# A change to a kernel

A Trainium2 kernel in raw Bass. Each change is traced through the code before it is run; then its result is given, and at the end why.

## The inputs

From the reference program:

~~~python
kernel_name = 'mk_gnn_resnorm_d1_gnn_r16_0762b3'
~~~

The reference program's inputs, by name, type and shape:

~~~text
x: float32 [512, 768]
src: int32 [16896]
dst: int32 [16896]
L0_gnn_W1: float32 [768, 6144]
L0_gnn_a_src1: float32 [8, 768]
L0_gnn_a_dst1: float32 [8, 768]
L0_gnn_b1: float32 [6144]
L0_gnn_W2: float32 [6144, 768]
L0_gnn_a_src2: float32 [1, 768]
L0_gnn_a_dst2: float32 [1, 768]
L0_gnn_b2: float32 [768]
~~~

## The kernel

This version passes the check below. Parts that the changes do not touch are left out, as marked.

~~~python
import concourse.bass as bass
from concourse import mybir
from contextlib import ExitStack
def gat_resnorm_kernel(nc, x, xT, src, dst, W1, as1, ad1, b1c, W2, as2, ad2, b2, out):
    f32, f32r, bf16 = mybir.dt.float32, mybir.dt.float32r, mybir.dt.bfloat16
    i32, u16, f16 = mybir.dt.int32, mybir.dt.uint16, mybir.dt.float16
    ALU, ACT = mybir.AluOpType, mybir.ActivationFunctionType
    N, D, H, E = 512, 768, 8, 16896
    NT, FT = N // 128, D // 128
    HALF = D // 2
    EJ = E // 128
    GROUPS = [27, 27, 26, 26, 26]
    STARTS = [sum(GROUPS[:g]) for g in range(len(GROUPS) + 1)]
    OHR = 11
    FIELD = 4096
    SLOPE, EPS, LN_EPS, BIG = 0.2, 1e-16, 1e-5, 1e30
# ... lines 17 to 24 stand in the diff
    for h in range(EARLY, H):
        LOADS += [("w2", h - 1, k) for k in range(FT)]
        LOADS += [("w1", h + 1, k) for k in range(FT) if h + 1 < H]
    LOADS += [("w2", H - 1, k) for k in range(FT)]
# ... lines 29 to 42 stand in the diff
    with ctx:
        def sem(name):
            return ctx.enter_context(nc.semaphore(name))
        def sb(name, shape, dt, where=ctx):
            return where.enter_context(nc.sbuf_tensor(name, shape, dt))
        xTh = sb("xTh", [128, FT, N], f32r)
        xTl = sb("xTl", [128, FT, N], f32r)
# ... lines 50 to 52 left out
        Mk = sb("Mk", [128, NT, N], bf16)
        Wr = sb("Wr", [128, NR, D], f32)
        W2h = sb("W2h", [128, N2, D], f32r)
        W2l = sb("W2l", [128, N2, D], f32r)
        h32 = sb("h32", [128, 2, D], f32)
        hh = sb("hh", [128, NT, D], f32r)
        with ExitStack() as c5:
            xin = sb("xin", [128, FT, N], f32, c5)
# ... lines 61 to 66 stand in the diff
        asd = sb("asd", [128, 2, 2, NT], f32)
        amx = sb("amx", [128, NT], f32)
# ... lines 69 to 72 left out
        junk = sb("junk", [128, D], bf16)
        with ExitStack() as c1:
            W1h = sb("W1h", [128, FT, D], f32r, c1)
            W1l = sb("W1l", [128, FT, D], f32r, c1)
# ... lines 77 to 104 left out
        L = sb("L", [128, NT, N], f32)
        Ph = sb("Ph", [128, NT, N], f32r)
        Pl = sb("Pl", [128, NT, N], f32r)
        y2 = sb("y2", [128, N], f32)
        gh = sb("gh", [128, FT, N], f32r)
        gl = sb("gl", [128, FT, N], f32r)
        ys = [L[:, 0, :], L[:, 1, :], y2[:, :]]
# ... lines 112 to 118 stand in the diff
        hs = nc.dram_tensor("h_rows", (2, NT, 128, D), f32, kind="Internal").ap()
        def Ocols(t):
            return [(O[t][:, 0:512], 0, 512), (O[4 + t // 2][:, 256 * (t % 2):256 * (t % 2) + 256], 512, 768)]
# ... lines 122 to 124 left out
                  [(2, *Ocols(2)[1]), (3, *Ocols(3)[1])], [(2, *Ocols(2)[0])], [(3, *Ocols(3)[0])]]
        outv = out.rearrange("(t p) f -> p t f", p=128)
# ... lines 127 to 133 stand in the diff
        s_ohd, s_ohsd, s_ds, s_ohsa, s_hist = (sem(n) for n in ("s_ohd", "s_ohsd", "s_ds", "s_ohsa", "s_hist"))
        s_ji, s_CT, s_CTt, s_mk = (sem(n) for n in ("s_ji", "s_CT", "s_CTt", "s_mk"))
        s_xh, s_xl, s_w1h, s_w1l, s_w2h, s_w2l = (sem(n) for n in ("s_xh", "s_xl", "s_w1h", "s_w1l", "s_w2h", "s_w2l"))
# ... lines 137 to 143 stand in the diff
        s_res, s_st, s_mv, s_sq, s_rs, s_nm, s_fin = (sem(n) for n in ("s_res", "s_st", "s_mv", "s_sq", "s_rs", "s_nm", "s_fin"))
        def oh_value(j):
            return (s_ohsa, ACT_J.index(j) + 1) if on_act(j) else (s_ohsd, DVE_J.index(j) + 1)
# ... lines 147 to 149 left out
            return s_Pl, 2 + 4 * (h - 1) + t + 1
        def Pl_tail(part, t):
# ... lines 152 to 161 stand in the diff
                return s_h32, 8 * h + n + 1
            if kind == "as":
                return s_amx, NT * h + NT
            if kind == "r2":
                return s_L, NT * (h + n) + NT
# ... lines 167 to 173 stand in the diff
        def sync_program(e):
            e.dma_start(si[:, :], src.rearrange("(p j) -> p j", p=128)).then_inc(s_src, 16)
            e.dma_start(di[:, :], dst.rearrange("(p j) -> p j", p=128)).then_inc(s_dst, 16)
            def load_raw(kind, h, k):
                n = LOAD_AT[kind, h, k]
                if n >= NR:
                    was, wh, wk = LOADS[n - NR]
                    if was == "w1":
                        e.wait_ge(s_w1l, FT * wh + wk + 1)
                    else:
                        e.wait_ge(s_w2l, FT * wh + wk + 1)
                if kind == "w1":
                    e.dma_start(Wr[:, n % NR, :], W1[128 * k:128 * k + 128, D * h:D * h + D]).then_inc(s_wr[n % NR], 16)
                else:
                    e.dma_start(Wr[:, n % NR, :], W2[D * h + 128 * k:D * h + 128 * k + 128, :]).then_inc(s_wr[n % NR], 16)
            def load_abc(h):
                if h > 1:
                    e.wait_ge(s_asd, 8 * (h - 2) + 8)
                for i, a in enumerate((as1, ad1)):
                    e.dma_start(abc[:, h % 2, i, :], a[h:h + 1, :].broadcast_to([128, D])).then_inc(s_abc[2 * (h % 2) + i], 16)
# ... lines 194 to 204 stand in the diff
                    load_raw("w1", 0, k)
                else:
                    e.dma_start(Wx[:, :], W1[128 * k:128 * k + 128, 0:D]).then_inc(s_wx, 16)
            load_abc(0)
            e.dma_start(b1s[:, :], b1c).then_inc(s_b1, 16)
            load_abc(1)
# ... lines 211 to 245 stand in the diff
                for k in range(FT):
                    load_raw("w2", h - 1, k)
# ... lines 248 to 266 left out
        def scalar_program(e):
            def one_hot(j):
# ... lines 269 to 279 left out
            def evict(g):
                e.wait_ge(s_hist, 2 * STARTS[g + 1])
                if g > 1:
                    e.wait_ge(s_CT, 2 * (g - 1))
                for b in range(2):
                    e.mul(ji[:, g % 2, b, :], O[2 * (g % 2) + b][:, :], 65536.0 / FIELD).then_inc(s_ji, 1)
            def high_x(k):
# ... lines 287 to 296 stand in the diff
                else:
                    n, v = raw_slot("w1", h, k)
                    e.wait_ge(s_wr[n], v)
                    e.copy(w1_tile(h, k)[0], Wr[:, n, :]).then_inc(s_w1h, 1)
            def high_w2(h, k):
                n, v = raw_slot("w2", h, k)
                m = FT * h + k
                if m >= N2:
                    e.wait_ge(s_C, m - N2 + 1)
                else:
                    e.wait_ge(s_B, 16)
                e.wait_ge(s_wr[n], v)
                e.copy(W2h[:, m % N2, :], Wr[:, n, :]).then_inc(s_w2h, 1)
# ... lines 310 to 331 stand in the diff
            def scores(h, n, lo, hi, b2k, free, bc, between=None):
                d0, d1 = 128 * lo, 128 * hi
                for u in range(NT + 2):
                    if between:
                        between(u)
                    if u < NT:
# ... lines 338 to 342 left out
                        e.activation(L[:, u, d0:d1], b2k[:, d0:d1], ACT.Identity, bias=as02[:, u:u + 1], scale=1.0).then_inc(s_L, 1)
                    if 1 <= u <= NT:
                        e.wait_ge(s_lk, NT * n + u)
                        e.activation(L[:, u - 1, d0:d1], L[:, u - 1, d0:d1], ACT.Exp).then_inc(s_exp, 1)
                    if u >= 2:
                        e.wait_ge(s_P, NT * n + u - 1)
# ... lines 349 to 360 stand in the diff
                    e.wait_ge(s_b1, 16)
                e.wait_ge(s_y, m + 1)
                if c > 1:
                    e.wait_ge(s_g, m - 1)
                e.activation(exs[c % 2], ys[c % NY], ACT.Exp, bias=b1s[:, m:m + 1], scale=1.0).then_inc(s_ex, 1)
            def high_g(h, c):
                m = FT * h + c
                e.wait_ge(s_g, m + 1)
                if h:
                    e.wait_ge(s_C, m - FT + 1)
                e.copy(gh[:, c, :], ys[c % NY]).then_inc(s_gh, 1)
            e.wait_ge(s_cst, 2)
            e.activation(as02[:, 0:1], idn[:, 0:1], ACT.Abs)
# ... lines 374 to 444 stand in the diff
                            evict_B(h, t, c)
                        high_h(h, t)
# ... lines 447 to 449 left out
                    high_w2(h - 1, 5)
                    scores(h, h, 0, NT, ring_bank("r2", h, 0), (gl_value(h - 1, FT - 1), (s_g, FT * h)), 3 * h + 2)
# ... lines 452 to 472 stand in the diff
                e.wait_ge(s_C, 45 + 3)
                e.copy(res[:, t, 512:768], Ocols(t)[1][0]).then_inc(s_h32, 1)
                e.wait_ge(s_C, 45 + 3 * (t + 1) + 3)
                e.copy(res[:, t, 0:512], Ocols(t)[0][0]).then_inc(s_h32, 1)
                if t == 0:
                    e.wait_ge(s_A, FT * H)
# ... lines 479 to 501 left out
        def vector_program(e):
            def one_hot(j):
                r = j % OHR
                if j == 0:
                    e.wait_ge(s_iof, 1)
                    e.wait_ge(s_key, 4)
                if j >= OHR:
                    e.wait_ge(s_hist, 2 * (j - OHR) + 2)
                e.tensor_scalar(ohd[:, r, :], iof[:, :], df[:, j:j + 1], None, ALU.is_equal).then_inc(s_ohd, 1)
                if not on_act(j):
                    e.tensor_scalar(ohs[:, r, :], iof[:, 0:256], uf[:, j:j + 1], wf[:, j:j + 1], ALU.is_equal, ALU.mult).then_inc(s_ohsd, 1)
            def accumulate(g):
                e.wait_ge(s_ji, 2 * g + 2)
                for f in range(2):
                    part, to = jp[:, g % 2, :, :, f], cv[:, f, :, :]
                    if g == 0:
                        e.tensor_scalar(to, part, 1.0 if f else FIELD / 65536.0, None, ALU.mult).then_inc(s_CT, 1)
                    else:
                        e.wait_ge(s_CT, 2 * g + f - 1)
                        e.scalar_tensor_tensor(
                            out=to, in0=part, scalar=1.0 if f else FIELD / 65536.0, in1=to, op0=ALU.mult, op1=ALU.add).then_inc(s_CT, 1)
            def low_x(k):
                e.wait_ge(s_xh, k + 1)
                e.tensor_tensor(xTl[:, k, :], xin[:, k, :], xTh[:, k, :].bitcast(f32), ALU.subtract).then_inc(s_xl, 1)
            def low_w1(h, k):
                raw = Wx[:, :] if h == 0 and k == FT - 1 else Wr[:, raw_slot("w1", h, k)[0], :]
                hi, lo = w1_tile(h, k)
                e.wait_ge(s_w1h, FT * h + k + 1)
                e.tensor_tensor(lo, raw, hi.bitcast(f32), ALU.subtract).then_inc(s_w1l, 1)
# ... lines 531 to 536 stand in the diff
                        out=(junk2 if h == H and i else junk)[:, :], in0=get, in1=a_ap[:, i, :], op0=ALU.mult, op1=ALU.add,
                        scale=1.0, scalar=0.0, accum_out=asd[:, h % 2, i, t:t + 1]).then_inc(s_asd, 1)
            def wait_abc(h):
                for i in range(2):
# ... lines 541 to 547 stand in the diff
                n = 2 * h if h < H else 2 * H + lo
# ... lines 549 to 560 stand in the diff
                e.wait_ge(s_zm, n // 2 + 1)
                e.scalar_tensor_tensor(
                    out=mc[:, lo:hi], in0=zm[:, lo:hi], scalar=SLOPE, in1=zm[:, lo:hi], op0=ALU.mult, op1=ALU.max).then_inc(s_mc, 1)
                e.wait_ge(s_mc, n // 2 + 1)
                e.tensor_tensor(r12[:, 0, lo:hi], ad, mc[:, lo:hi], ALU.subtract).then_inc(s_r12, 1)
                e.scalar_tensor_tensor(
                    out=r12[:, 1, lo:hi], in0=ad, scalar=SLOPE, in1=mc[:, lo:hi], op0=ALU.mult, op1=ALU.subtract).then_inc(s_r12, 1)
            def scores(h, n, lo, hi, b1k, bc):
                d0, d1 = 128 * lo, 128 * hi
                for u in range(NT + 1):
# ... lines 571 to 577 left out
                    if u >= 1:
# ... lines 579 to 583 left out
                        if h == 0 and u in (2, 4):
                            e.wait_ge(s_P, u)
                            e.tensor_tensor((y2, rb)[u // 2 - 1][:, :], L[:, u - 2, :], L[:, u - 1, :], ALU.add).then_inc(s_sd, 1)
# ... lines 587 to 600 stand in the diff
                if c == 0:
                    e.wait_ge(s_rb, h + 1)
                e.tensor_tensor(ys[c % NY], ring_bank("A", h, c)[:, :], rb[:, :], ALU.mult).then_inc(s_y, 1)
# ... lines 604 to 620 left out
            e.tensor_scalar(up[:, :], si[:, :], 256.0, 1.0, ALU.is_ge, ALU.mult).then_inc(s_key, 1)
# ... lines 622 to 674 stand in the diff
                            wait_abc(h)
# ... lines 676 to 697 stand in the diff
                        low_g(h, c - 2)
# ... lines 699 to 781 left out
        def gpsimd_program(e):
            def low_w1(h, k):
                n, _ = raw_slot("w1", h, k)
                e.wait_ge(s_w1h, FT * h + k + 1)
                e.tensor_tensor(W1l[:, k, :], Wr[:, n, :], W1h[:, k, :].bitcast(f32), ALU.subtract).then_inc(s_w1l, 1)
            def low_w2(h, k):
                n, _ = raw_slot("w2", h, k)
                m = FT * h + k
                e.wait_ge(s_w2h, m + 1)
                e.tensor_tensor(W2l[:, m % N2, :], Wr[:, n, :], W2h[:, m % N2, :].bitcast(f32), ALU.subtract).then_inc(s_w2l, 1)
# ... lines 792 to 794 left out
            def sums_P(n, d0, d1, low):
                for i, (a, b) in enumerate(((0, 1), (2, 3), (0, 2))):
# ... lines 797 to 801 left out
                    e.tensor_tensor(L[:, a, d0:d1], L[:, a, d0:d1], L[:, b, d0:d1], ALU.add).then_inc(s_sm, 1)
            e.iota(ioi[:, :], pattern=[[1, N]], base=0, channel_multiplier=0).then_inc(s_io, 1)
            e.memset(idn[:, :], 0.0).then_inc(s_cst, 1)
            e.wait_ge(s_cst, 1)
            e.affine_select(
                out=idn[:, :], in_=idn[:, :], compare_op=ALU.not_equal, fill=1.0, base=0,
# ... lines 808 to 830 stand in the diff
                    low_P(h, t, 0, N)
                sums_P(h - 1, 0, N, lambda t, h=h: Pl_value(h, t))
# ... lines 833 to 847 left out
        def tensor_program(e):
            def take(*use):
                if use not in OWN:
                    n = RING_AT[use]
                    if n > 1:
                        e.wait_ge(*released(RING[n - 2]))
                return ring_bank(*use)
            def half_B(h, t, c, bank, between=None):
                for f in range(FT):
# ... lines 857 to 862 left out
                    xs, ws = slice(128 * t, 128 * t + 128), slice(HALF * c, HALF * c + HALF)
# ... lines 864 to 872 left out
            def count_block(j):
                g = max(i for i in range(len(GROUPS)) if STARTS[i] <= j)
                r = j % OHR
                if j == STARTS[g] and g > 1:
                    e.wait_ge(s_ji, 2 * (g - 2) + 2)
                e.wait_ge(s_ohd, j + 1)
                e.wait_ge(*oh_value(j))
                for q in range(2):
                    e.matmul(O[2 * (g % 2) + q][:, :], ohs[:, r, 128 * q:128 * q + 128], ohd[:, r, :],
                             start=j == STARTS[g], stop=j == STARTS[g + 1] - 1).then_inc(s_hist, 1)
# ... lines 883 to 886 left out
            def sources(h, ready):
                bank = take("as", h, 0)
                e.wait_ge(s_asd, ready)
                broadcast(bank, asd[:, h % 2, 0, :], range(NT))
            def targets(h, lo, hi, banks, ready):
                e.wait_ge(s_r12, ready)
                for i, bank in zip((1, 0), banks):
                    if bank is None:
                        bank = take(("r1", "r2")[i], h, 1 if h == H else 0)
# ... lines 896 to 905 stand in the diff
                    cs = slice(128 * c, 128 * c + 128)
                    if c == 0:
                        e.wait_ge(s_hh, NT * h + t + 1)
# ... lines 909 to 912 left out
                    e.matmul(bank[:, :], hh[:, t, cs], Pl[:, t, :], start=False, stop=False)
# ... lines 914 to 919 stand in the diff
                q = m % N2
                for p, (ga, wa) in enumerate(((gh, W2h), (gh, W2l), (gl, W2h))):
# ... lines 922 to 926 left out
                    else:
                        e.wait_ge(*gl_value(h, c))
# ... lines 929 to 946 stand in the diff
                    for d in range(NT):
                        for s in range(NT):
# ... lines 949 to 972 stand in the diff
                    stage_A(h, c)
# ... lines 974 to 982 left out
            def stage_D(d, t, i):
                ob, lo, hi = D_pieces(d)[i]
                ds, n = slice(128 * d, 128 * d + 128), H + d // 2
# ... lines 986 to 1002 left out
            def tail_denominators(part):
                bank = take("tail", part, 0)
# ... lines 1005 to 1049 left out
~~~

## The check

Each version is built for the chip and then run in the instruction-level simulator with its race detector on. The run must end, and the outputs must be finite and agree with the reference within bounds. A version can fail by a data race, a semaphore race, a deadlock, NaN or inf, wrong values, a read of memory that it has not written, or a refusal by the build. The simulator fills memory that was never written with NaN and refuses most reads of bytes that still belong to an earlier tile.

## Change 1, to the kernel above

~~~diff
--- before.py
+++ after.py
@@ -17,8 +17,9 @@
     NR, N2, NY, LASTC = 5, 4, 3, 3
     EV, DE = 4, 12
     EARLY = 3
-    X_AT = [11 + 7 * k for k in range(6)]
-    B_AT = [48 + 4 * i for i in range(8)] + [83 + 5 * i for i in range(8)]
+    FIRST = 6
+    B_AT = [18, 30, 42, 54, 72, 86, 100, 114]
+    B_OF = [(0, n) for n in range(4, 8)] + [(1, n) for n in range(4)]
     LOADS = [("w1", 0, k) for k in range(FT - 1)]
     LOADS += [("w1", h, k) for h in (1, 2) for k in range(FT)] + [("w2", 0, k) for k in range(FT)]
     LOADS += [("w1", 3, k) for k in range(FT)] + [("w2", 1, k) for k in range(FT)]
@@ -29,14 +30,17 @@
     LOAD_AT = {key: i for i, key in enumerate(LOADS)}
     def raw_slot(*key):
         return LOAD_AT[key] % NR, 16 * (LOAD_AT[key] // NR + 1)
-    RING = [("B", h, n) for h in range(EARLY) for n in range(8)] + [("A", 0, 4), ("A", 0, 5)]
-    for h in range(1, H):
-        RING += [("B", h, n) for n in range(8) if h >= EARLY]
+    RING = [("B", 0, n) for n in (0, 1, 4, 5, 6, 7)] + [("B", 1, n) for n in range(8)] + [("B", 2, n) for n in range(4)]
+    RING += [("A", 0, 4), ("A", 0, 5)] + [("B", 2, n) for n in range(4, 8)]
+    RING += [("as", 2, 0), ("den", 1, 0)] + [("A", 1, c) for c in range(FT)]
+    RING += [("r2", 2, 0), ("r1", 2, 0), ("den", 2, 0)] + [("A", 2, c) for c in range(FT)]
+    for h in range(EARLY, H):
+        RING += [("B", h, n) for n in range(8)]
         RING += [("as", h, 0), ("r2", h, 0), ("r1", h, 0), ("den", h, 0)] + [("A", h, c) for c in range(FT)]
     RING += [("as", H, 0), ("r2", H, 1), ("r1", H, 1), ("tail", 0, 0), ("tail", 1, 0)]
     RING_AT = {use: i for i, use in enumerate(RING)}
     def on_act(j):
-        return j % 8 in ((2, 6) if j < 52 else (2, 4, 7))
+        return j == 1 or j >= 14 and j % 16 in (1, 3, 5, 8, 10, 12, 14)
     ACT_J = [j for j in range(EJ) if on_act(j)]
     DVE_J = [j for j in range(EJ) if not on_act(j)]
     ctx = ExitStack()
@@ -61,6 +65,7 @@
         hl = sb("hl", [128, NT, D], f32r)
         abc = sb("abc", [128, 2, 2, D], f32)
         rb = sb("rb", [128, N], f32)
+        dcl = sb("dcl", [128, NT], f32)
         idn = sb("idn", [128, 128], f32)
         oner = sb("oner", [128, 2], f32r)
         b1s = sb("b1s", [128, H * FT], f32)
@@ -112,7 +117,8 @@
         exs = [L[:, 2, :], L[:, 3, :]]
         O = [ctx.enter_context(nc.psum_tensor(f"O{i}", [128, 512], f32)) for i in range(6)]
         R = [ctx.enter_context(nc.psum_tensor(f"R{i}", [128, 512], f32)) for i in range(2)]
-        OWN = {("as", 0, 0): O[4], ("r2", 0, 0): O[0], ("r1", 0, 0): O[1], ("den", 0, 0): O[5],
+        OWN = {("B", 0, 2): O[4], ("B", 0, 3): O[5], ("as", 0, 0): O[4], ("as", 1, 0): O[5], ("den", 0, 0): O[4],
+               ("r2", 0, 0): O[0], ("r1", 0, 0): O[1], ("r2", 1, 0): O[2], ("r1", 1, 0): O[3],
                ("A", 0, 0): O[2], ("A", 0, 1): O[3], ("A", 0, 2): O[0], ("A", 0, 3): O[1]}
         def ring_bank(*use):
             return OWN[use] if use in OWN else R[RING_AT[use] % 2]
@@ -127,7 +133,7 @@
         s_src, s_dst, s_b1, s_out = sem("s_src"), sem("s_dst"), sem("s_b1"), sem("s_out")
         s_wr = [sem(f"s_wr{i}") for i in range(NR)]
         s_xin, s_wx = [sem(f"s_xin{k}") for k in range(FT)], sem("s_wx")
-        s_sto, s_rel = [sem("s_sto0"), sem("s_sto1")], [sem("s_rel0"), sem("s_rel1")]
+        s_sto, s_rel = [sem("s_sto0"), sem("s_sto1")], [sem(f"s_rel{t}") for t in range(NT)]
         s_abc = [sem(f"s_abc{i}") for i in range(4)]
         s_xr, s_b2, s_a2 = sem("s_xr"), sem("s_b2"), [sem("s_a20"), sem("s_a21")]
         s_io, s_cst, s_eps, s_iof, s_key, s_nu = (sem(n) for n in ("s_io", "s_cst", "s_eps", "s_iof", "s_key", "s_nu"))
@@ -137,7 +143,7 @@
         s_B, s_h32, s_hh, s_hl, s_asd = (sem(n) for n in ("s_B", "s_h32", "s_hh", "s_hl", "s_asd"))
         s_as02, s_bc, s_amx, s_zm, s_mc, s_r12 = (sem(n) for n in ("s_as02", "s_bc", "s_amx", "s_zm", "s_mc", "s_r12"))
         s_L, s_lk, s_exp, s_P, s_Ph, s_Pl, s_Pd = (sem(n) for n in ("s_L", "s_lk", "s_exp", "s_P", "s_Ph", "s_Pl", "s_Pd"))
-        s_sm, s_sd, s_smh, s_sml, s_den, s_rb0, s_rb = (sem(n) for n in ("s_sm", "s_sd", "s_smh", "s_sml", "s_den", "s_rb0", "s_rb"))
+        s_sm, s_sd, s_den, s_rb0, s_rc, s_rt, s_rb = (sem(n) for n in ("s_sm", "s_sd", "s_den", "s_rb0", "s_rc", "s_rt", "s_rb"))
         s_A, s_y, s_ex, s_em, s_g, s_gh, s_gl, s_C = (
             sem(n) for n in ("s_A", "s_y", "s_ex", "s_em", "s_g", "s_gh", "s_gl", "s_C"))
         s_xb, s_hl8, s_prt, s_D, s_dn0, s_dn = (sem(n) for n in ("s_xb", "s_hl8", "s_prt", "s_D", "s_dn0", "s_dn"))
@@ -152,10 +158,14 @@
             return (s_Pd, 2 + 2 * part + t // 2 + 1) if t % 2 else (s_Pl, 30 + 2 * part + t // 2 + 1)
         def gl_value(h, c):
             return s_gl, FT * h + c + 1
-        def sum_value(h):
-            return (s_sm, 3 * h) if h else (s_sd, 3)
+        glr = gl[:, :, :].rearrange("p c n -> p (c n)")
         def w1_tile(h, k):
-            return (W2h[:, k, :], W2l[:, k, :]) if h == 1 and k < N2 else (W1h[:, k, :], W1l[:, k, :])
+            if h != 1:
+                return W1h[:, k, :], W1l[:, k, :]
+            if k < N2:
+                return W2h[:, k, :], W2l[:, k, :]
+            n = 2 * (k - N2)
+            return glr[:, D * n:D * n + D], glr[:, D * n + D:D * n + 2 * D]
         def released(use):
             kind, h, n = use
             if kind == "B":
@@ -167,7 +177,7 @@
             if kind == "r1":
                 return s_lk, NT * (h + n) + NT
             if kind == "den":
-                return s_rb0, h + 1
+                return s_rb, h + 1
             if kind == "A":
                 return s_y, FT * h + n + 1
             return s_dn0, h + 1
@@ -194,11 +204,11 @@
             def store_h(h, t):
                 e.wait_ge(s_h32, 8 * h + 2 * t + 2)
                 e.dma_start(hs[h - 1, t, :, :], h32[:, t % 2, :]).then_inc(s_sto[t % 2], 16)
-            def reload_h(h, t):
-                e.wait_ge(s_sto[t % 2], 64)
-                if h > 1 or t > 1:
-                    e.wait_ge(s_hl, NT * h + t - 1)
-                e.dma_start(h32[:, t % 2, :], hs[h - 1, t, :, :]).then_inc(s_rel[t % 2], 16)
+            def reload_h(h):
+                e.wait_ge(s_A, FT * h)
+                for t in range(NT):
+                    e.wait_ge(s_sto[t % 2], 32 * (h - 1) + 16 * (t // 2 + 1))
+                    e.dma_start(hl[:, t, :].bitcast(f32), hs[h - 1, t, :, :]).then_inc(s_rel[t], 16)
             for k in range(FT):
                 e.dma_start(xin[:, k, :], xT[128 * k:128 * k + 128, :]).then_inc(s_xin[k], 16)
                 if k < FT - 1:
@@ -211,35 +221,32 @@
             for h in (1, 2):
                 for k in range(FT):
                     load_raw("w1", h, k)
+            load_abc(2)
+            load_raw("w2", 0, 0)
+            load_raw("w2", 0, 1)
             store_h(1, 0)
-            for k in range(3):
+            for k in range(2, 5):
                 load_raw("w2", 0, k)
-            for t in range(1, NT):
-                store_h(1, t)
-            load_abc(2)
-            load_raw("w2", 0, 3)
-            load_raw("w2", 0, 4)
+            store_h(1, 1)
+            store_h(1, 2)
+            store_h(1, 3)
             store_h(2, 0)
             load_raw("w2", 0, 5)
             load_raw("w1", 3, 0)
+            load_raw("w1", 3, 1)
             store_h(2, 1)
-            load_raw("w1", 3, 1)
+            load_raw("w1", 3, 2)
+            reload_h(1)
             store_h(2, 2)
             store_h(2, 3)
-            reload_h(1, 0)
-            reload_h(1, 1)
-            load_raw("w1", 3, 2)
-            reload_h(1, 2)
-            reload_h(1, 3)
             for k in range(3, FT):
                 load_raw("w1", 3, k)
-            reload_h(2, 0)
-            reload_h(2, 1)
-            for k in range(FT):
+            load_abc(3)
+            for k in range(4):
                 load_raw("w2", 1, k)
-            load_abc(3)
-            reload_h(2, 2)
-            reload_h(2, 3)
+            reload_h(2)
+            for k in range(4, FT):
+                load_raw("w2", 1, k)
             for h in range(EARLY, H):
                 if h + 1 < H:
                     load_abc(h + 1)
@@ -287,10 +294,8 @@
                 e.wait_ge(s_xin[k], 16)
                 e.copy(xTh[:, k, :], xin[:, k, :]).then_inc(s_xh, 1)
             def high_w1(h, k):
-                if h == 1 and k >= N2 or h == 2 and k < N2:
-                    e.wait_ge(s_B, 8)
-                elif h > 1:
-                    e.wait_ge(s_B, 8 * h)
+                if h > 1:
+                    e.wait_ge(s_B, 8 if h == 2 else 8 * h)
                 if h == 0 and k == FT - 1:
                     e.wait_ge(s_wx, 16)
                     e.copy(w1_tile(h, k)[0], Wx[:, :]).then_inc(s_w1h, 1)
@@ -310,22 +315,22 @@
             def evict_B(h, t, c):
                 if c == 0 and (h or t > 1):
                     m = NT * h + t - 2
-                    if m < NT or h >= EARLY:
+                    if m < NT or h > EARLY or h == EARLY and t > 1:
                         e.wait_ge(s_hl, m + 1)
                     else:
                         e.wait_ge(s_sto[t % 2], 16 * ((m - NT) // 2 + 1))
-                        if m < 2 * NT:
-                            e.wait_ge(s_asd, 2 * m + 2)
+                        e.wait_ge(s_asd, 2 * m + 2)
                 e.wait_ge(s_B, 8 * h + 2 * t + c + 1)
                 e.copy(h32[:, t % 2, HALF * c:HALF * c + HALF], ring_bank("B", h, 2 * t + c)[:, 0:HALF]).then_inc(s_h32, 1)
             def high_h(h, t):
                 if h and t == 0:
                     e.wait_ge(s_A, FT * h)
                 if 0 < h < EARLY:
-                    e.wait_ge(s_rel[t % 2], 32 * (h - 1) + 16 * (t // 2 + 1))
+                    e.wait_ge(s_rel[t], 16 * h)
+                    e.copy(hh[:, t, :], hl[:, t, :].bitcast(f32)).then_inc(s_hh, 1)
                 else:
                     e.wait_ge(s_h32, 8 * h + 2 * t + 2)
-                e.copy(hh[:, t, :], h32[:, t % 2, :]).then_inc(s_hh, 1)
+                    e.copy(hh[:, t, :], h32[:, t % 2, :]).then_inc(s_hh, 1)
             def scaled_as(h, ready):
                 e.wait_ge(s_asd, ready)
                 e.mul(as02[:, :], asd[:, h % 2, 0, :], SLOPE).then_inc(s_as02, 1)
@@ -349,12 +354,11 @@
                         if u == 2 and h:
                             e.wait_ge(s_A, FT * h)
                         e.copy(Ph[:, u - 2, d0:d1], L[:, u - 2, d0:d1]).then_inc(s_Ph, 1)
-            def high_sum(h):
-                s, v = sum_value(h)
-                e.wait_ge(s, v)
+            def reciprocals(h):
+                e.wait_ge(s_rt, h + 1)
                 if h:
-                    e.wait_ge(s_C, FT * (h - 1) + 1)
-                e.copy(gh[:, 0, :], L[:, 0, :] if h else y2[:, :]).then_inc(s_smh, 1)
+                    e.wait_ge(s_y, FT * h)
+                e.copy(rb[:, :], ring_bank("den", h, 0)[:, :]).then_inc(s_rb, 1)
             def exp_y(h, c):
                 m = FT * h + c
                 if m == 0:
@@ -374,71 +378,65 @@
             e.wait_ge(s_key, 4)
             e.mul(nuf[:, :], uf[:, :], -1.0).then_inc(s_nu, 1)
             e.mul(nwf[:, :], wf[:, :], -1.0).then_inc(s_nu, 1)
-            for j in range(OHR):
-                if on_act(j):
-                    one_hot(j)
             for j in range(EJ):
-                if j in X_AT:
-                    high_x(X_AT.index(j))
-                    high_w1(0, X_AT.index(j))
-                if j - 1 in B_AT:
-                    h, n = divmod(B_AT.index(j - 1), 8)
+                if FIRST <= j < FIRST + FT:
+                    high_x(j - FIRST)
+                    high_w1(0, j - FIRST)
+                if j == 23:
+                    for t in range(2):
+                        evict_B(0, t, 0)
+                        evict_B(0, t, 1)
+                        high_h(0, t)
+                if j - OHR - 1 in B_AT:
+                    h, n = B_OF[B_AT.index(j - OHR - 1)]
                     evict_B(h, n // 2, n % 2)
                     if h == 0 and n % 2:
                         high_h(0, n // 2)
-                if j in B_AT[2:6]:
-                    high_w1(1, B_AT[2:6].index(j))
-                if j - 2 == B_AT[7]:
-                    high_w1(1, 4)
-                    high_w1(1, 5)
-                if j in B_AT[9:13]:
-                    high_w1(2, B_AT[9:13].index(j))
-                if j - 2 == B_AT[15]:
-                    high_w1(2, 4)
-                    high_w1(2, 5)
-                if j + OHR < EJ and on_act(j + OHR):
-                    one_hot(j + OHR)
-                if j - EV in STARTS[1:5]:
-                    evict(STARTS.index(j - EV) - 1)
+                if j in range(34, 34 + 6 * FT, 6):
+                    high_w1(1, (j - 34) // 6)
+                if j in range(76, 76 + 6 * FT, 6):
+                    high_w1(2, (j - 76) // 6)
+                if j - OHR - 1 in STARTS[1:5]:
+                    evict(STARTS.index(j - OHR - 1) - 1)
+                if on_act(j):
+                    one_hot(j)
+            scaled_as(0, 8)
             evict(len(GROUPS) - 1)
-            high_w2(0, 0)
-            evict_B(2, 0, 0)
-            high_w2(0, 1)
-            evict_B(2, 0, 1)
-            high_w2(0, 2)
-            scaled_as(0, 8)
-            evict_B(2, 1, 0)
-            evict_B(2, 1, 1)
+            for t in (2, 3):
+                evict_B(1, t, 0)
+                evict_B(1, t, 1)
             def head_2(u):
                 if u in (2, 4):
-                    evict_B(2, 2, u // 2 - 1)
+                    evict_B(2, 0, u // 2 - 1)
             scores(0, 0, 0, NT, ring_bank("r2", 0, 0), (), 2, head_2)
-            evict_B(2, 3, 0)
-            high_sum(0)
-            high_w2(0, 3)
-            evict_B(2, 3, 1)
+            evict_B(2, 1, 0)
+            high_w2(0, 0)
+            high_w2(0, 1)
+            evict_B(2, 1, 1)
             for h in range(H):
-                if 0 < h < EARLY:
-                    high_h(h, 0)
-                    high_h(h, 1)
-                    if h == 1:
-                        high_w2(0, 4)
-                        high_w2(0, 5)
-                        high_w1(3, 0)
-                        high_w1(3, 1)
-                    else:
-                        high_w2(1, 2)
-                        high_w2(1, 3)
-                        high_h(2, 2)
-                        high_h(2, 3)
-                        high_w2(1, 4)
-                        high_w2(1, 5)
-                    scaled_as(h, 8 * h + 8)
-                    scores(h, h, 0, NT, ring_bank("r2", h, 0), (gl_value(h - 1, FT - 1), (s_g, FT * h)), 3 * h + 2)
-                    if h == 1:
-                        high_h(1, 2)
-                        high_h(1, 3)
-                    high_sum(h)
+                if h == 1:
+                    scaled_as(1, 16)
+                    high_h(1, 0)
+                    high_h(1, 1)
+                    def head_2(u):
+                        if u in (2, 4):
+                            evict_B(2, 3, u // 2 - 1)
+                    scores(1, 1, 0, NT, ring_bank("r2", 1, 0), (gl_value(0, FT - 1), (s_g, FT)), 5, head_2)
+                    high_h(1, 2)
+                    high_h(1, 3)
+                    high_w2(0, 4)
+                    high_w2(0, 5)
+                    for k in range(3):
+                        high_w1(3, k)
+                if h == 2:
+                    for t in range(NT):
+                        high_h(2, t)
+                    high_w2(1, 2)
+                    high_w2(1, 3)
+                    high_w2(1, 4)
+                    scaled_as(2, 24)
+                    scores(2, 2, 0, NT, ring_bank("r2", 2, 0), (gl_value(1, FT - 1), (s_g, 2 * FT)), 8)
+                    high_w2(1, 5)
                 if h >= EARLY:
                     for t in range(NT):
                         for c in range(2):
@@ -452,21 +450,27 @@
                     for c in range(2, FT):
                         if h + 1 < H:
                             high_w1(h + 1, c - 2)
-                    high_sum(h)
+                reciprocals(h)
                 for c in range(FT):
                     exp_y(h, c)
                     if c:
                         high_g(h, c - 1)
-                    if h == 1:
-                        if c < 4:
-                            high_w1(3, c + 2)
+                    if h == 0 and c < 2:
+                        high_w2(0, c + 2)
+                    if h == 0 and c == FT - 1:
+                        evict_B(2, 2, 0)
+                    if h == 1 and c < 5:
+                        if c < 3:
+                            high_w1(3, c + 3)
                         else:
-                            high_w2(1, c - 4)
+                            high_w2(1, c - 3)
                     if EARLY <= h < H - 1 and c < 2:
                         high_w1(h + 1, 4 + c)
                     if h == H - 1 and c < N2:
                         high_w2(h, c)
                 high_g(h, FT - 1)
+                if h == 0:
+                    evict_B(2, 2, 1)
             high_w2(H - 1, 4)
             high_w2(H - 1, 5)
             for t in range(2):
@@ -531,6 +535,8 @@
             def sums_h(h, t, get, a_ap):
                 for i in range(2):
                     n = 8 * h + 2 * t + i
+                    if n in (18, 24):
+                        e.wait_ge(s_amx, NT * (2 if n == 18 else 3))
                     if n and (h < H or t or not i):
                         e.wait_ge(s_asd, n if h < H else n - 1 if t else n)
                     e.tensor_tensor_reduce(
@@ -541,7 +547,7 @@
                     e.wait_ge(s_abc[2 * (h % 2) + i], 16 * (h // 2 + 1))
             def low_h(h, t):
                 e.wait_ge(s_hh, NT * h + t + 1)
-                e.tensor_tensor(hl[:, t, :], h32[:, t % 2, :], hh[:, t, :].bitcast(f32), ALU.subtract).then_inc(s_hl, 1)
+                e.tensor_tensor(hl[:, t, :], hl[:, t, :].bitcast(f32) if 0 < h < EARLY else h32[:, t % 2, :], hh[:, t, :].bitcast(f32), ALU.subtract).then_inc(s_hl, 1)
             def maxima(h, lo, hi, bank):
                 par = h % 2
                 ad = asd[:, par, 1, lo:hi]
@@ -549,12 +555,17 @@
                 for t in range(lo, hi):
                     if t == 0:
                         e.wait_ge(s_bc, 3 * h + 1)
-                        if h:
+                        if h >= EARLY:
                             e.wait_ge(s_A, FT * h)
                     if h == 0:
                         e.wait_ge(s_mk, t + 1)
+                    if 0 < h < EARLY:
+                        if t:
+                            e.wait_ge(s_amx, NT * h + t)
+                        else:
+                            e.wait_ge(s_asd, (18, 24)[h - 1])
                     e.tensor_tensor_reduce(
-                        out=Pl[:, t, :], in0=bank[:, :], in1=Mk[:, t, :], op0=ALU.add, op1=ALU.max, scale=1.0, scalar=-3e38,
+                        out=junk[:, 0:N] if 0 < h < EARLY else Pl[:, t, :], in0=bank[:, :], in1=Mk[:, t, :], op0=ALU.add, op1=ALU.max, scale=1.0, scalar=-3e38,
                         accum_out=amx[:, t:t + 1]).then_inc(s_amx, 1)
                 e.wait_ge(s_amx, NT * h + hi)
                 e.tensor_tensor(zm[:, lo:hi], amx[:, lo:hi], ad, ALU.add).then_inc(s_zm, 1)
@@ -587,14 +598,12 @@
             def low_P(n, t, d0, d1):
                 e.wait_ge(s_Ph, NT * n + t + 1)
                 e.tensor_tensor(Pl[:, t, d0:d1], L[:, t, d0:d1], Ph[:, t, d0:d1].bitcast(f32), ALU.subtract).then_inc(s_Pd, 1)
-            def low_sum(h):
-                e.wait_ge(s_smh, h + 1)
-                e.tensor_tensor(gl[:, 0, :], L[:, 0, :] if h else y2[:, :], gh[:, 0, :].bitcast(f32), ALU.subtract).then_inc(s_sml, 1)
-            def reciprocals(h, bank):
+            def reciprocals(h):
                 e.wait_ge(s_den, h + 1)
-                e.tensor_scalar(rb[:, :], bank[:, :], EPS, None, ALU.add).then_inc(s_rb0, 1)
+                sums = ring_bank("den", h, 0)[:, 0:2 * NT].rearrange("p (d c) -> p d c", c=2)[:, :, 0]
+                e.tensor_scalar(dcl[:, :], sums, EPS, None, ALU.add).then_inc(s_rb0, 1)
                 e.wait_ge(s_rb0, h + 1)
-                e.reciprocal(rb[:, :], rb[:, :]).then_inc(s_rb, 1)
+                e.reciprocal(dcl[:, :], dcl[:, :]).then_inc(s_rc, 1)
             def scale_A(h, c):
                 m = FT * h + c
                 e.wait_ge(s_A, m + 1)
@@ -622,53 +631,61 @@
             e.wait_ge(s_key, 2)
             e.scalar_tensor_tensor(out=uf[:, :], in0=up[:, :], scalar=-256.0, in1=si[:, :], op0=ALU.mult, op1=ALU.add).then_inc(s_key, 1)
             e.tensor_scalar(wf[:, :], up[:, :], float(FIELD - 1), 1.0, ALU.mult, ALU.add).then_inc(s_key, 1)
-            for j in range(OHR):
+            for j in range(EJ):
+                if FIRST <= j < FIRST + FT:
+                    low_x(j - FIRST)
+                    low_w1(0, j - FIRST)
+                if j in (24, 30, 43, 67):
+                    t = (24, 30, 43, 67).index(j)
+                    if t == 0:
+                        wait_abc(0)
+                        e.wait_ge(s_xl, FT)
+                    e.wait_ge(s_h32, 2 * t + 2)
+                    sums_h(0, t, h32[:, t % 2, :], abc[:, 0, :, :])
+                    low_h(0, t)
+                if j in (99, 127):
+                    t = (99, 127).index(j)
+                    if t == 0:
+                        wait_abc(1)
+                    e.wait_ge(s_h32, 8 + 2 * t + 2)
+                    sums_h(1, t, h32[:, t, :], abc[:, 1, :, :])
+                if j in range(36, 36 + 6 * FT, 6):
+                    low_w1(1, (j - 36) // 6)
+                if j in range(78, 78 + 6 * FT, 6):
+                    low_w1(2, (j - 78) // 6)
+                if j in (41, 73, 95, 121):
+                    accumulate((41, 73, 95, 121).index(j))
                 one_hot(j)
-            for j in range(EJ):
-                if j - 2 in X_AT:
-                    low_x(X_AT.index(j - 2))
-                    low_w1(0, X_AT.index(j - 2))
-                if j - 2 in B_AT[1::2]:
-                    h, t = divmod(B_AT[1::2].index(j - 2), NT)
-                    if t == 0:
-                        wait_abc(h)
-                    e.wait_ge(s_h32, 8 * h + 2 * t + 2)
-                    sums_h(h, t, h32[:, t % 2, :], abc[:, h, :, :])
-                    if h == 0:
-                        low_h(0, t)
-                if j - 1 in B_AT[2:6]:
-                    low_w1(1, B_AT[2:6].index(j - 1))
-                if j - 3 == B_AT[7]:
-                    low_w1(1, 4)
-                    low_w1(1, 5)
-                if j - 1 in B_AT[9:13]:
-                    low_w1(2, B_AT[9:13].index(j - 1))
-                if j - 3 == B_AT[15]:
-                    low_w1(2, 4)
-                    low_w1(2, 5)
-                if j + OHR < EJ:
-                    one_hot(j + OHR)
-                if j - DE in STARTS[1:5]:
-                    accumulate(STARTS.index(j - DE) - 1)
             accumulate(len(GROUPS) - 1)
             for d in range(NT):
                 e.wait_ge(s_CTt, d + 1)
                 e.tensor_scalar(Mk[:, d, :], O[d][:, :], 0.0, -BIG, ALU.is_equal, ALU.mult).then_inc(s_mk, 1)
             maxima(0, 0, NT, ring_bank("as", 0, 0))
+            e.wait_ge(s_h32, 14)
+            sums_h(1, 2, h32[:, 0, :], abc[:, 1, :, :])
             scores(0, 0, 0, NT, ring_bank("r1", 0, 0), 3)
             e.wait_ge(s_sd, 2)
             e.tensor_tensor(y2[:, :], y2[:, :], rb[:, :], ALU.add).then_inc(s_sd, 1)
-            low_sum(0)
             low_P(0, 1, 0, N)
             low_P(0, 3, 0, N)
+            e.wait_ge(s_h32, 16)
+            sums_h(1, 3, h32[:, 1, :], abc[:, 1, :, :])
+            wait_abc(2)
+            e.wait_ge(s_h32, 18)
+            sums_h(2, 0, h32[:, 0, :], abc[:, 0, :, :])
             for h in range(H):
+                if h == 1:
+                    scores(1, 1, 0, NT, ring_bank("r1", 1, 0), 6)
+                    for t in (2, 3):
+                        e.wait_ge(s_h32, 16 + 2 * t + 2)
+                        sums_h(2, t, h32[:, t % 2, :], abc[:, 0, :, :])
+                    for t in range(NT):
+                        low_h(1, t)
+                    maxima(2, 0, NT, ring_bank("as", 2, 0))
                 if h == 2:
-                    low_h(2, 0)
-                    low_h(2, 1)
-                    for t in (2, 3):
-                        e.wait_ge(s_rel[t % 2], 64)
-                        sums_h(2, t, h32[:, t % 2, :], abc[:, 0, :, :])
+                    for t in range(NT):
                         low_h(2, t)
+                    scores(2, 2, 0, NT, ring_bank("r1", 2, 0), 9)
                 if h >= EARLY:
                     for t in range(NT):
                         if t == 0:
@@ -676,22 +693,13 @@
                         e.wait_ge(s_h32, 8 * h + 2 * t + 2)
                         sums_h(h, t, h32[:, t % 2, :], abc[:, h % 2, :, :])
                         low_h(h, t)
-                if h:
                     maxima(h, 0, NT, ring_bank("as", h, 0))
-                    if h == 1:
-                        low_h(1, 0)
-                        low_h(1, 1)
                     scores(h, h, 0, NT, ring_bank("r1", h, 0), 3 * h + 3)
-                    if h == 1:
-                        low_h(1, 2)
-                        low_h(1, 3)
-                    low_sum(h)
-                    if h == 1:
-                        wait_abc(2)
-                        for t in range(2):
-                            e.wait_ge(s_rel[t], 48)
-                            sums_h(2, t, h32[:, t, :], abc[:, 0, :, :])
-                reciprocals(h, ring_bank("den", h, 0))
+                reciprocals(h)
+                if h == 0:
+                    maxima(1, 0, NT, ring_bank("as", 1, 0))
+                    e.wait_ge(s_h32, 20)
+                    sums_h(2, 1, h32[:, 1, :], abc[:, 0, :, :])
                 for c in range(FT):
                     scale_A(h, c)
                     if c > 1:
@@ -808,23 +816,19 @@
                 pattern=[[-1, 128]], channel_multiplier=1).then_inc(s_cst, 1)
             e.wait_ge(s_cst, 2)
             e.tensor_scalar(oner[:, :], idn[:, 0:2], 0.0, 1.0, ALU.mult, ALU.add).then_inc(s_cst, 1)
-            for k in range(3):
-                low_w2(0, k)
             low_P(0, 0, 0, N)
             low_P(0, 2, 0, N)
-            low_w2(0, 3)
+            for k in range(N2):
+                low_w2(0, k)
             for h in range(1, H):
-                if h == 1:
+                if h == 2:
                     low_w2(0, 4)
                     low_w2(0, 5)
-                    low_w1(3, 0)
-                    low_w1(3, 1)
-                elif h == 2:
-                    for k in range(2, FT):
+                    for k in range(FT):
                         low_w1(3, k)
                     for k in range(FT):
                         low_w2(1, k)
-                else:
+                if h >= EARLY:
                     for k in range(FT):
                         low_w2(h - 1, k)
                 for t in range(NT):
@@ -896,10 +900,20 @@
                     broadcast(bank, r12[:, i, :], range(lo, hi))
             def denominators(h):
                 bank = take("den", h, 0)
-                e.wait_ge(s_smh, h + 1)
-                e.matmul(bank[:, :], oner[:, 0:1].broadcast_to([128, 128]), gh[:, 0, :], start=True, stop=False)
-                e.wait_ge(s_sml, h + 1)
-                e.matmul(bank[:, :], oner[:, 0:1].broadcast_to([128, 128]), gl[:, 0, :], start=False, stop=True).then_inc(s_den, 1)
+                if h == 0:
+                    e.wait_ge(s_amx, NT)
+                    e.wait_ge(s_cst, 3)
+                e.wait_ge(*((s_sm, 3 * h) if h else (s_sd, 3)))
+                for d in range(NT):
+                    ds = slice(128 * d, 128 * d + 128)
+                    m = e.matmul(bank[:, 2 * d:2 * d + 2], L[:, 0, ds] if h else y2[:, ds], oner[:, 0:2].bitcast(f32),
+                                 start=d == 0, stop=True, skip_group_check=True)
+                m.then_inc(s_den, 1)
+            def reciprocals(h):
+                e.wait_ge(s_rc, h + 1)
+                for d in range(NT):
+                    m = e.transpose(ring_bank("den", h, 0)[:, 128 * d:128 * d + 128], dcl[:, d:d + 1].broadcast_to([128, 128]), idn[:, :])
+                m.then_inc(s_rt, 1)
             def stage_A(h, c):
                 bank = take("A", h, c)
                 for t in range(NT):
@@ -914,6 +928,8 @@
                     if c == 0:
                         e.wait_ge(s_hl, NT * h + t + 1)
                     m = e.matmul(bank[:, :], hl[:, t, cs], Ph[:, t, :], start=False, stop=t == NT - 1)
+                    if c == 0 and t == 1:
+                        reciprocals(h)
                 m.then_inc(s_A, 1)
             def stage_C(h, c, groups=range(6)):
                 m = FT * h + c
@@ -929,18 +945,36 @@
                     first, last = h == 0 and c == 0 and p == 0, h == H - 1 and c == FT - 1 and p == 2
                     for n in groups:
                         if first:
-                            e.wait_ge(*((s_amx, NT), (s_y, 3), (s_y, 4), (s_rb0, 1), (s_y, 1), (s_y, 2))[n])
+                            e.wait_ge(*((s_rb, 1), (s_y, 3), (s_y, 4), (s_amx, 2 * NT), (s_L, 2 * NT), (s_lk, 2 * NT))[n])
                         for t, ob, lo, hi in PIECES[n]:
                             mm = e.matmul(ob, ga[:, c, 128 * t:128 * t + 128], wa[:, q, lo:hi],
                                           start=first and (hi - lo == 512 or t % 2 == 0), stop=last, skip_group_check=True)
                 mm.then_inc(s_C, 1)
-            for j in range(EJ):
+            for j in range(FIRST):
+                count_block(j)
+            banks = [take("B", 0, n) for n in range(4)]
+            for f in range(FT):
+                e.wait_ge(s_xh, f + 1)
+                e.wait_ge(s_w1h, f + 1)
+                for n in range(4):
+                    xs, ws = slice(128 * (n // 2), 128 * (n // 2) + 128), slice(HALF * (n % 2), HALF * (n % 2) + HALF)
+                    e.matmul(banks[n][:, 0:HALF], xTh[:, f, xs], W1h[:, f, ws], start=f == 0, stop=False)
+                e.wait_ge(s_xl, f + 1)
+                e.wait_ge(s_w1l, f + 1)
+                for n in range(4):
+                    xs, ws = slice(128 * (n // 2), 128 * (n // 2) + 128), slice(HALF * (n % 2), HALF * (n % 2) + HALF)
+                    e.matmul(banks[n][:, 0:HALF], xTh[:, f, xs], W1l[:, f, ws], start=False, stop=False)
+                    m = e.matmul(banks[n][:, 0:HALF], xTl[:, f, xs], W1h[:, f, ws], start=False, stop=f == FT - 1)
+                    if f == FT - 1:
+                        m.then_inc(s_B, 1)
+                count_block(FIRST + f)
+            for j in range(FIRST + FT, EJ):
                 if j in B_AT:
-                    h, n = divmod(B_AT.index(j), 8)
+                    h, n = B_OF[B_AT.index(j)]
                     half_B(h, n // 2, n % 2, take("B", h, n))
                 count_block(j)
-            for n in range(8):
-                if n == 2:
+            for n in range(4, 8):
+                if n == 6:
                     e.wait_ge(s_CT, 2 * len(GROUPS))
                     e.wait_ge(s_cst, 2)
                     e.wait_ge(s_ji, 2 * len(GROUPS))
@@ -949,24 +983,34 @@
                             m = e.transpose(O[d][:, 128 * s:128 * s + 128], CT[:, s, 128 * d:128 * d + 128], idn[:, :])
                         m.then_inc(s_CTt, 1)
                     sources(0, 8)
+                half_B(1, n // 2, n % 2, take("B", 1, n))
+            for n in range(4):
                 half_B(2, n // 2, n % 2, take("B", 2, n),
-                       (lambda: targets(0, 0, NT, (ring_bank("r2", 0, 0), ring_bank("r1", 0, 0)), 2)) if n == 4 else None)
+                       (lambda: targets(0, 0, NT, (ring_bank("r2", 0, 0), ring_bank("r1", 0, 0)), 2)) if n == 0 else None)
+            sources(1, 16)
+            denominators(0)
             for c in range(FT):
                 if c == 2:
-                    denominators(0)
                     e.wait_ge(s_L, NT)
                 if c == 3:
                     e.wait_ge(s_lk, NT)
                 stage_A(0, c)
+            for n in range(4, 8):
+                if n == 6:
+                    e.wait_ge(s_y, 2)
+                    targets(1, 0, NT, (ring_bank("r2", 1, 0), ring_bank("r1", 1, 0)), 4)
+                half_B(2, n // 2, n % 2, take("B", 2, n))
             for h in range(1, H):
                 if h >= EARLY:
                     for n in range(8):
                         half_B(h, n // 2, n % 2, take("B", h, n))
                 for c in range(FT):
                     stage_C(h - 1, c)
-                    if c == (2 if h == 2 else 0):
+                    if c == 3 and h == 1:
+                        sources(2, 24)
+                    if c == 0 and h >= EARLY:
                         sources(h, 8 * h + 8)
-                    if c == (3 if h == 2 else 1):
+                    if c == (0 if h == 2 else 1) and h > 1:
                         targets(h, 0, NT, (None, None), 2 * h + 2)
                 denominators(h)
                 for c in range(FT):
~~~

### Trace

1. Inventory.
- Constants: `X_AT` goes; `FIRST`, a new `B_AT` and `B_OF` appear. `RING`, `OWN` and `on_act` are redrawn.
- Buffers: `dcl` is new. Head 1 tiles k=4,5 move into `gl`.
- Semaphores: `s_rel` becomes four; `s_rc` and `s_rt` replace `s_smh` and `s_sml`. `released("den")` becomes `s_rb`.
- Sync: stores, loads and reloads are reordered, and reloads land in `hl`.
- Scalar: the count loop, evictions, `reciprocals` and `high_h` change.
- Vector: count loop, `sums_h`, `low_h`, `maxima` output and head order change.
- Pool: `low_w2` and `low_w1` move.
- Tensor: fp32 denominators, transposes, a four-bank opening, and targets/sources order change.

2. Opening. `count_block(0..5)` needs one-hots only. The banks for `("B",0,0..3)` are R0, R1, O4, O5; counting uses O0 to O3, so they are disjoint. Each bank gets `start=f == 0`, and `s_B` rises in order n=0..3. At j=18, `take("B",0,4)` is ring index 2 and waits `s_h32>=1`. Scalar provides it at j==23. Its one-hots before that which reuse a slot (14, 17, 19, 21) take those of blocks 3, 6, 8 and 10, already counted. No cycle there.

3. Middle of the count loop. B(0,6) at 42 is index 4 and waits `s_h32>=5`, from Scalar j=30. That eviction needs `s_hl>=1`, from Vector j=24, which needs `s_h32>=2` from Scalar j=23. B(1,0) at 72 waits `s_h32>=7` (Scalar 54) and head 1 weights (high at 64, low at 66). Scalar's eviction for it at 84 waits `s_hl>=3`, from Vector j=43. B(1,3) at 114 is evicted at 126; Vector j=127 waits `s_h32>=12`. Every wait points backwards.

4. Count groups. `evict` runs at j=39, 65, 91, 117; `accumulate` at 41, 73, 95, 121. Evict(2) wants `s_CT>=2` (from 41), evict(3) wants 4 (from 73), and the last wants 6 (from 95). Block 53 opens g=2 at STARTS[2]=54 with `s_ji>=2`, given at 39. These agree.

5. Head 1 tiles in `gl`. Four runs of 768 fill 6*512=3072 elements exactly. The later writer `low_g(0,·)` follows `sums_h(1,3)` on Vector, which waited `s_h32>=16`, so B(1) has finished reading. Head 2 writes W1h after `s_B>=8`, and head 1 does not use W1h. Could `gl` share bytes with the count buffers, being allocated after the `c1` block? The allocations of lines 77 to 104 are left out; this stays unknown.

6. `hl` has the size of `xin`, 12288 bytes, and may lie over it. Vector's first `low_h` follows `e.wait_ge(s_xl, FT)`, and `low_x` itself follows `high_x`, so both readers are done.

7. Stores and slots. evict_B(1,2,0): m=4, `s_sto0>=16`, `s_asd>=10` (Vector j=99). evict_B(2,0,0): m=6, sto0 32, asd 14, from `sums_h(1,2)` before Vector's `scores(0)`. evict_B(2,1,0): asd 16, from `sums_h(1,3)` after it; Scalar is also past its scores. evict_B(2,3,0): sto1 48, which includes store (2,1). Sync first issues w1(3,1), LOADS index 24, waiting `s_w2l>=3`; `high_w2(0,2)` comes at head 0, c=0. evict_B(3,0,0): sto0 64, asd 22. Two stores on one semaphore are never both in flight, because the next eviction waits for the previous store.

8. Reload. `reload_h(1)` waits `s_A>=6`, so PE has left `hl`, then sto 16,16,32,32. `high_h(1,t)` waits `s_rel[t]>=16`. `low_h` subtracts in place after `s_hh`. Head 2 uses `s_A>=12`, sto 48,48,64,64 and `s_rel` 32. One DMA per semaphore at a time agrees with the Trainium skill's DMA page.

9. Ring after counting. B(2,0) is index 14 and waits B(1,6), `s_h32>=15`. A(0,4), index 18, waits 19; A(0,5) waits 20. B(2,4) waits `s_y>=5`; B(2,6) waits `s_h32>=21`, given by Scalar at head 0 c=5; B(2,7) waits 22, after `high_g(0,5)`. as2 is 24, den1 25, A(1,0) 26, r2 32, r1 33, den2 34, A(2,0) 35, B(3,0) 41. Tensor takes them in that order.

10. Owned banks. O4: B(0,2), then as0 behind `s_asd>=8`, then den0 behind `s_amx>=4`, then stage C behind `s_rb>=1`. O5: as1, then stage C after `s_amx>=8`. O2 and O3: A(0,0), A(0,1), then r2/r1 of head 1 after `s_y>=2`, then C after `s_L>=8` and `s_lk>=8`. O0 and O1 wait `s_L>=4` and `s_lk>=4`, then `s_y` 3 and 4. Each reuse has its wait.

11. Broadcast count. Sources and targets issue as 0, 0, 1, 1, 2, 2, so `s_bc` is 1, 3, 4, 6, 7, 9. The arguments 5/6 and 8/9 and maxima's `3*h+1` match.

12. Denominators. The matmul contracts source partitions of `L[:,0,ds]`, giving destination sums on partitions in columns 2d, 2d+1. Only d=0 clears; the PSUM page of the Trainium skill says later writes onto clear bits overwrite. Vector picks column 0 of each pair. `dcl[:,d]` broadcast and transposed gives value j in column j of every row. The transposes follow `s_rc`, so Vector has left the bank. Scalar waits `s_rt` and old `s_y>=6h` before writing `rb`; `scale_A` waits `s_rb`. fp32 on both sides is legal.

13. Does the transpose inside stage_A lock? For h=1 it needs `s_rc>=2`. Vector reaches it after `low_h(1,·)` and `maxima(2)`, whose bank is filled at stage_C(0,3), earlier on Tensor. A(1,0) waits `s_amx>=12`, also earlier. A(1,1) waits `s_rb>=2`, after the transposes. For h=0, Vector's `reciprocals` precedes `maxima(1)`, and `sources(1)` precedes it on Tensor.

14. Pool against Scalar. At h=2 Pool does `low_w2(1,5)` before `low_P(2,·)`, while Scalar issues `high_w2(1,5)` after `scores(2)`. The printed scores wait on `s_lk`, `s_P` and `s_A`, from Vector and Tensor; the free waits are `s_gl` and `s_g`. No Pool wait for head 2 is printed. `high_w2(1,4)` waits `s_C>=7`, stage_C(1,0), which needs only older tiles. w1(3,5), index 28, waits `s_w1l>=19`, which Pool gives after `low_w2(0,5)`.

15. `junk` and `asd`. maxima(1) waits `s_asd>=18`, `sums_h` n=18 waits amx 8, maxima(2) waits 24, and n=24 waits amx 12. Write-after-write is ordered. `sums_h(2,0)` overwrites `asd[:,0]` after `scores(0)`, which implies scaled_as(0), the broadcasts and maxima(0) are finished.

16. Weighing. No fault is met on the printed lines. The riskiest access is the early write of head 1 tiles into `gl`, whose later reuse is closed by `s_h32>=16`; its overlap with left-out buffers cannot be closed here, nor can the fit after `dcl` adds 16 bytes. The forecast is a pass, with a race in unseen aliasing as the main alternative.

Verdict before the run: it passes the check (chance of passing: 73 in 100).

### Result

The version passed the check. It also gave the right result on a Trainium2 chip.

## Why change 1 passed

A near version failed with a data race:

~~~text
RaceCondition: Single-core race (core 0)
READ(oner) without proper synchronization with prior op WRITE(oner) which is Pool instruction #9, but this READ is only synchronized with Pool instructions through #8.
Prior Instruction I-3259 :  PL TensorScalarPtr wait:S[s_cst]>=2 out=[dt.float32r@oner_set:[[2, 128], [1, 2]]] in=[dt.float32@idn_set:[[128, 128], [1, 2]], 0, 1] op0=AluOpType.mult reverse0=False op1=AluOpType.add reverse1=False apply_transpose=False is_tensor_scalar_addr=False is_scalar_tensor_tensor=False is_tensor_tensor_scan=False negate_second_output=False  update:S[s_cst]++1
[cut]
~~~

From that version to this one:

~~~diff
--- before.py
+++ after.py
@@ -903,4 +903,5 @@
                 if h == 0:
                     e.wait_ge(s_amx, NT)
+                    e.wait_ge(s_cst, 3)
                 e.wait_ge(*((s_sm, 3 * h) if h else (s_sd, 3)))
                 for d in range(NT):
~~~

The easy break is the moved `denominators(0)`. Its fp32 matmuls read `oner`, written by Pool's third `s_cst` increment, while Tensor had waited only `e.wait_ge(s_cst, 2)` for `idn`. The sum waits, `(s_sd, 3)` here, come from Vector and carry no order from that Pool write. The added `e.wait_ge(s_cst, 3)` does. Pool makes three printed increments (memset, `affine_select`, `oner`) and only waits on `s_cst` before the third, so the wait can be met.

The near version lacks just that line. Its message names the `oner` write as Pool #9 and a read synchronized only through #8. The blamed reader is cut, but the added line places it as the head 0 denominator matmul. The deciding rule, from the message: a read on another engine needs an ordering path from the write itself.

In the kernel before the change, `denominators(0)` waited `s_smh`. That followed `evict_B(2, 3, 0)`, which needs `s_sto[1]` at 48. Sync issues the store (2,1) after `load_raw("w1", 3, 0)`, which waits `s_w2l>=2`, raised by Pool after `oner`. The change removes `high_sum` and with it this long path. The pass covers simulator and chip; the near version on a chip: not run.

The trace in hindsight. The forecast was right. Steps 2, 3 and 7 to 13 close most of the slot, bank and semaphore risks, but step 12 never asks who writes `oner` before its first read; the line that decides the near version goes unmentioned.

Step 4 is false twice. "`evict` runs at j=39, 65, 91, 117": with STARTS 27, 54, 80, 106 and OHR+1 = 12 it is 39, 66, 92, 118. "Block 53 opens g=2": block 54 does. Its order conclusions still hold.

Steps 5 and 14 rest on left-out lines (aliasing of `gl`, waits in `scores`); the pass settles both doubts, and the fit after `dcl`'s 16 bytes in step 16.

To carry over. When a consumer moves earlier or its waits are replaced, trace each operand, constants included, to its writer's own semaphore value: a removed wait may have carried the only ordering path for a constant.
